# A change to a kernel

A Trainium2 kernel in raw Bass. Each change is traced through the code before it is run; then its result is given, and at the end why.

## The inputs

From the reference program:

~~~python
kernel_name = 'mk_perceiver_d1_seqx_r4_e1e522'
~~~

The reference program's inputs, by name, type and shape:

~~~text
x: float32 [64, 64, 256]
ctx_768: float32 [64, 256, 192]
L0_xattn_Wv: float32 [128, 256]
L0_xattn_bv: float32 [128]
L0_xattn_Wt: float32 [128, 192]
L0_xattn_bt: float32 [128]
L0_attn_wq: float32 [256, 256]
L0_attn_bq: float32 [256]
L0_attn_wk: float32 [256, 256]
L0_attn_bk: float32 [256]
L0_attn_wv: float32 [256, 256]
L0_attn_bv: float32 [256]
L0_attn_wo: float32 [256, 256]
L0_attn_bo: float32 [256]
L0_ffn_router_w: float32 [256, 14]
L0_ffn_w1: float32 [14, 256, 512]
L0_ffn_b1: float32 [14, 512]
L0_ffn_w2: float32 [14, 512, 256]
L0_ffn_b2: float32 [14, 256]
~~~

## The kernel

This version passes the check below. Parts that the changes do not touch are left out, as marked.

~~~python
from contextlib import ExitStack
import numpy as np
import concourse.bass as bass
from concourse import mybir
F32 = mybir.dt.float32
BF16 = mybir.dt.bfloat16
U32 = mybir.dt.uint32
I32 = mybir.dt.int32
ALU = mybir.AluOpType
ACT = mybir.ActivationFunctionType
AX = mybir.AxisListType
P = 128
B, S, D = 64, 64, 256
SC, DC, H = 256, 192, 128
NH, HD = 16, 16
E, F = 14, 512
NTOK = B * S
NT = NTOK // P
# ... lines 19 to 23 left out
HC = P // HD
NPAIR = NH // 2
RG = P // 2
HG = RG // HD
VW = 2 * (HD + 1)
# ... lines 29 to 32 left out
REGION = NTOK + P
PAD0 = 8
REC = 264
R_RSTD, R_MEAN, R_VAR, R_PROB, R_TOK = D, D + 1, D + 2, D + 3, D + 4
NOWHERE = 1 << 20
LN_EPS, ATT_EPS, COS_EPS = 1e-5, 1e-8, 1e-8
ZEROED, CONSTS = 4, 12
LO, HI = 8, 28
RING, RLO, RHI = 8, 12, 28
RESTS = 12
TURN = 4
GROUP = 4
# ... lines 45 to 50 left out
def need(engine, semaphore, value, most=None):
    if isinstance(value, int):
        if value <= 0:
            return
        if most is not None:
            value = min(value, most)
    engine.wait_ge(semaphore, value)
def run_steps(engine, step, first, last, lo=LO, hi=HI, turn=TURN):
    for i in range(first, lo):
# ... lines 60 to 65 left out
def live(t):
    return not isinstance(t, int) or 0 <= t < NT
def paired(t):
    return not isinstance(t, int) or 0 <= t < NB
def run_slots(engine, step, first, last, used_tab, begin=0):
    run_steps(engine, lambda i, k: step(i, k, (0, EVEN)), begin, EVEN + last, HEAD + 1, EVEN - 4, RECS)
    used = engine.value_load(used_tab[0:1, 0:1], min_val=0, max_val=NSLOT)
    with engine.If(used > EVEN):
        for i in range(EVEN + first, NSLOT + last):
# ... lines 75 to 77 left out
def arrivals(t, slot, ring, each):
    if isinstance(t, int):
        return each * (t // ring + 1)
    return (t - slot) * (each // ring) + each
def build(nc, x, ctxT, wvT, wtT, xb, wqT, wkT, avT, woT, bq, bk, bv, bo, boc, woN, routerT, w1, w2, b1T, b2, out):
    routed = nc.dram_tensor("routed", ((E + 1) * REGION, REC), F32).ap()
    ctx = ExitStack()
    with ctx:
        def sb(name, shape, dtype=F32):
            return ctx.enter_context(nc.sbuf_tensor(name, shape, dtype))
        def sem(name):
            return ctx.enter_context(nc.semaphore(name))
# ... lines 90 to 142 left out
        vd = arena[:, 8192:8192 + 4 * NPAIR * VW].rearrange("p (s b n j) -> p s b n j", s=2, b=2, n=NPAIR)
# ... lines 144 to 155 left out
        xn = sb("xn", [P, 2, D])
        xnT = sb("xnT", [P, 2, D])
        stats = sb("stats", [P, 2, 6])
        mv = sb("mv", [P, 2, 2, 2])
        mean = sb("mean", [P, NT])
        vareps = sb("vareps", [P, NT])
        rstd = sb("rstd", [P, NT])
# ... lines 163 to 170 stand in the diff
        rsum = sb("rsum", [P, NH])
        o_n = sb("o_n", [P, D])
        ov = sb("ov", [P, D])
        dot = sb("dot", [P, NH])
        coef = sb("coef", [P, NH])
        along = sb("along", [P, D])
        o_f = sb("o_f", [P, 2, D])
# ... lines 178 to 180 left out
        rec = sb("rec", [P, RING, REC])
# ... lines 182 to 191 left out
        lcs = sb("lcs", [P, GROUP, E])
        expl = sb("expl", [P, GROUP, E])
        lsum = sb("lsum", [P, GROUP])
        ranked = sb("ranked", [P, GROUP, E])
        rank = sb("rank", [P, GROUP])
        posf = sb("posf", [P, GROUP])
        pos = sb("pos", [P, RING, 1], U32)
# ... lines 199 to 218 left out
            return psum[:, n * 512:n * 512 + width]
        fold = bank(1)[:, 400:400 + 4 * E].rearrange("p (n e) -> p n e", e=E)
        def turn_bank(t):
            return bank(5 if isinstance(t, int) and t < 2 else 1, D)
        def hid_bank(p):
            return bank(4 * (1 - p))
        def t_bank(p, b):
# ... lines 226 to 232 stand in the diff
        y_out = [sem(f"y_out{n}") for n in range(4)]
        names = """
            first_made
            mask_made wv_in wt_in xb_in ctx_head_in consts_in zeroed consts_made vd_ones w2_in b2_in pads_out
# ... lines 237 to 243 stand in the diff
            lmax_ok lc_ok cand_ok arg_ok onehot_ok rank_psum ranked_ok rank_ok esum_ok earlier_ok
            lcs_ok expl_ok lsum_ok prob_ok token_ok
            posf_ok pos_ok head_psum head_ok count_psum plan columns_ok rows_psum plan_ok
            g_token g_xg g_xT_psum g_xT g_hT_psum g_hT g_y_psum g_ysum g_y
        """.split()
        s = {n: sem(n) for n in names}
        block = ctx.enter_context(nc.Block())
        @block.sync
        def _(sp):
# ... lines 253 to 256 left out
            def load_x(i, k):
                need(sp, x_in[k], arrivals(i - 4, k, 4, 16))
                sp.dma_start(tok[:, bass.ds(i * 2 * D, 2 * D)].rearrange("p (j d) -> p j d", j=2),
                             x[bass.ds(i * 2 * P, 2 * P), :].rearrange("(j p) d -> p j d", j=2)).then_inc(x_in[k], 16)
            def load_tokens(i, k):
                if isinstance(i, int) and i == 6:
                    for to, source in rest:
                        sp.dma_start(to, source).then_inc(s["consts_in"], 16)
                if isinstance(i, int) and i == 0:
                    load_x(0, 0)
                    sp.dma_start(ctx_in_sb[:, 0, 0:2 * SC], ctxT[0, :, 0:2 * SC]).then_inc(s["ctx_head_in"], 16)
                    load_x(1, 1)
                    sp.dma_start(ctx_in_sb[:, 0, 2 * SC:CW], ctxT[0, :, 2 * SC:CW]).then_inc(ctx_in[0], 16)
                else:
                    need(sp, s["t_psum"], i - 3)
                    sp.dma_start(ctx_in_sb[:, k], ctxT[bass.ds(i, 1)].rearrange("o p j -> (o p) j"))\
# ... lines 273 to 275 left out
            run_steps(sp, load_tokens, 0, NB, 8, 12)
            sp.wait_ge(s["consts_made"], CONSTS)
            sp.dma_start(routed.rearrange("(e r) c -> r e c", r=REGION)[0:P],
                         pad_rec[:, :].unsqueeze(1).broadcast_to([P, E + 1, REC])).then_inc(s["pads_out"], 16)
            sp.wait_ge(s["zeroed"], ZEROED)
            def attention_moves(i, k):
                p = k % 2
                if isinstance(i, int) and i == LO - 1:
                    sp.wait_ge(s["cos_sbuf"], NB)
                if live(i):
                    need(sp, s["s_psum"], i - 1)
                if isinstance(i, int) and i >= LO + W2N:
                    sp.wait_ge(s["x3_ok"], E)
                    for e in range(2 * (i - LO - W2N), min(2 * (i - LO - W2N) + 2, E)):
                        sp.dma_start(b2_s[:, e * D:(e + 1) * D], b2[e:e + 1, :].broadcast_to([P, D]))\
                            .then_inc(s["b2_in"], 16)
# ... lines 292 to 303 stand in the diff
                    for r in range(RING):
                        sp.wait_ge(rec_out[r], arrivals(NT - RING + r, r, RING, 16))
                e = sp.value_load(expert_tab[0:1, bass.ds(i, 1)], min_val=0, max_val=E - 1)
                at = sp.value_load(base_tab[0:1, bass.ds(i, 1)], min_val=0, max_val=E * REGION)
                def load_record():
                    need(sp, s["g_y"], i - RECS + 1)
                    need(sp, s["g_token"], i - RECS + 1)
                    sp.dma_start(slot_rec[:, k, :], routed[bass.ds(at, P), :]).then_inc(rec_in[k], 16)
                def load_w1():
                    need(sp, s["g_hT_psum"], i - 3)
                    sp.dma_start(w1_s[:, k % 4, :], w1[bass.ds(e, 1)].rearrange("o p j -> (o p) j"))\
# ... lines 315 to 321 left out
                if isinstance(i, int) and i == part[1] - 1:
                    for t in range(i - 3, i + 1):
                        sp.wait_ge(y_out[t % 4], arrivals(t, t % 4, 4, 16))
            run_steps(sp, attention_moves, 0, NT - 1, LO, LO + W2N)
            sp.wait_ge(s["head_ok"], 2)
            sp.wait_ge(s["pads_out"], 16)
            for r in range(RING):
                sp.wait_ge(rec_out[r], arrivals(HEADT - RING + r, r, RING, 16))
            load_slot(0, 0, (0, EVEN))
            attention_moves(NT - 1, (NT - 1) % TURN)
            run_slots(sp, load_slot, 0, 0, used_tab, 1)
        @block.gpsimd
        def _(pool):
# ... lines 335 to 339 left out
            def later_consts(i):
                if 4 <= i < 6:
                    half = 2 * NPAIR * VW
                    pool.memset(arena[:, 8192 + (i - 4) * half:8192 + (i - 3) * half], 0.0).then_inc(s["zeroed"], 1)
                    pool.memset((rec, pad_rec)[i - 4][:], 0.0).then_inc(s["zeroed"], 1)
                elif i == 6:
                    for tile, value in ((before16, 1.0), (zero_u, 0), (ones16, 1.0), (earlier, 1.0)):
                        pool.memset(tile[:], value).then_inc(s["consts_made"], 1)
                    pool.wait_ge(s["consts_made"], 4)
# ... lines 349 to 354 stand in the diff
                    pool.affine_select(out=head_of[:, :, :], in_=head_of[:, :, :], compare_op=ALU.is_gt, fill=0.0, base=1,
                                       pattern=[[-HD, HG], [-RG, 2]], channel_multiplier=1).then_inc(s["mask_made"], 1)
                    pool.wait_ge(s["mask_made"], 2)
                    pool.affine_select(out=head_of[:, :, :], in_=head_of[:, :, :], compare_op=ALU.is_gt, fill=0.0, base=HD,
                                       pattern=[[HD, HG], [RG, 2]], channel_multiplier=-1).then_inc(s["mask_made"], 1)
                    pool.wait_ge(s["mask_made"], 3)
                    pool.tensor_tensor(head_mask[:, :], head_of[:, :, 0], head_of[:, :, 1], ALU.add)\
                        .then_inc(s["mask_made"], 1)
                elif i == 7:
                    for tile, step, base, row in ((iota_e, 1, -E, 0), (region0, REGION, -P, 0), (slot_no, 0, -HEAD, 1),
# ... lines 365 to 370 left out
            def context_step(j, k):
                n, p, q = j + 4, k % 2, k % 2
                if paired(n):
                    need(pool, s["a_stats"], n + 1)
                    pool.tensor_tensor(pair_vareps[:, p], pair_mv[:, p, :, 1], eps[:, :].broadcast_to([P, 2]), ALU.add)\
# ... lines 376 to 381 left out
                if paired(b):
                    pair = bass.ds(b * 2, 2)
                    need(pool, s["stats_ok"], b + 1)
                    pool.tensor_tensor(vareps[:, pair], mv[:, 1 - p, :, 1], eps[:, :].broadcast_to([P, 2]), ALU.add)\
# ... lines 386 to 391 left out
                    pool.tensor_tensor(std[:, pair], vareps[:, pair], rstd[:, pair], ALU.mult).then_inc(s["std_ok"], 1)
                if paired(j):
                    need(pool, s["cos_sbuf"], j + 1)
                    both = tok[:, bass.ds(j * 2 * D, 2 * D)]
                    pool.tensor_tensor(both, both, cos[:, q, :], ALU.add).then_inc(s["tok_sum"], 1)
                if isinstance(j, int) and -2 <= j < 6:
                    later_consts(j + 2)
            def attention_step(i, k):
# ... lines 400 to 403 left out
                def settled(x, r):
                    grouped = x + GROUP - r % GROUP
                    need(pool, s["pos_ok"], grouped)
                    need(pool, s["prob_ok"], grouped)
                    need(pool, s["token_ok"], grouped)
                    need(pool, s["rstd3_ok"], grouped)
                def send(x, r):
                    if isinstance(x, int):
                        settled(x, r)
                    pool.indirect_dma_start(out=routed, out_offset=bass.IndirectOffsetOnAxis(ap=pos[:, r, :], axis=0),
                                            in_=rec[:, r, :], in_offset=None).then_inc(rec_out[r], 16)
                if not isinstance(x, int):
                    settled(x, (k - 9) % RING)
                if live(y):
                    need(pool, s["on_ok"], y + 1)
                    pool.tensor_tensor(ov[:, :], o_n[:, :], v_s[:, (k - 3) % 4, :], ALU.mult).then_inc(s["ov_ok"], 1)
                if live(y):
                    need(pool, s["coef_ok"], y + 1)
                    v_y = v_s[:, (k - 3) % 4, :].rearrange("p (h d) -> p h d", h=NH)
                    pool.tensor_tensor(along[:, :].rearrange("p (h d) -> p h d", h=NH), v_y,
                                       coef[:, :].unsqueeze(2).broadcast_to([P, NH, HD]), ALU.mult)\
                        .then_inc(s["along_ok"], 1)
                if live(w) and k % GROUP == GROUP - 1:
                    r = slice((k - 7) % RING, (k - 7) % RING + GROUP)
                    need(pool, s["stats3_ok"], w + 1)
                    pool.tensor_tensor(vareps3[:, :], rec[:, r, R_VAR], eps[:, :].broadcast_to([P, GROUP]), ALU.add)\
                        .then_inc(s["vareps3_ok"], GROUP)
                    pool.tensor_copy(rec[:, r, R_TOK].bitcast(U32), token_ids[:, bass.ds(w - 3, GROUP)])\
                        .then_inc(s["token_ok"], GROUP)
                    need(pool, s["vareps3_ok"], w + 1)
                    pool.tensor_tensor(rec[:, r, R_RSTD], vareps3[:, :], mhalf[:, :].broadcast_to([P, GROUP]), ALU.pow)\
                        .then_inc(s["rstd3_ok"], GROUP)
                if live(i):
                    need(pool, s["xn_ok"], i + 1)
                    pool.tensor_tensor(rows(i), rows(i), bo_s[:, :], ALU.add).then_inc(s["bo_added"], 1)
                for x in sent:
# ... lines 440 to 447 stand in the diff
            pool.wait_ge(s["consts_made"], CONSTS)
            attention_step(0, 0)
            context_step(NB - 1, NB - 1)
            attention_step(1, 1)
            context_step(NB, NB)
            run_steps(pool, attention_step, 2, NT + 2, RLO, RHI, RING)
            def expert_step(i, k, part):
# ... lines 455 to 458 left out
                if within(t, part):
                    need(pool, rec_in[n], arrivals(t, n, RECS, 16))
                    if not isinstance(t, int) or t >= 4:
                        need(pool, y_out[r], arrivals(t - 4, r, 4, 16))
                    pool.tensor_tensor(token_of[:, r, :], slot_rec[:, n, R_TOK:R_TOK + 1].bitcast(U32), zero_u[:, :],
                                       ALU.add).then_inc(s["g_token"], 1)
                if not within(i, part):
                    return
                if isinstance(i, int) and i == HEAD:
                    for n in range(HEAD - 3, HEAD):
                        pool.wait_ge(y_out[n % 4], arrivals(n, n % 4, 4, 16))
# ... lines 470 to 475 left out
            send = attention_step(NT + 2, 2)
            for x in range(HEADT, HEADT + 3):
                send(x, x % RING)
            slot_step(0)
            send(HEADT + 3, (HEADT + 3) % RING)
            slot_step(1)
            attention_step(NT + 3, 3)
            slot_step(2)
            for x in range(NT - GROUP, NT - 2):
                send(x, x % RING)
            slot_step(3)
            for x in range(NT - 2, NT):
                send(x, x % RING)
            run_slots(pool, expert_step, -1, 0, used_tab, 4)
        @block.vector
        def _(dve):
            dve.wait_ge(s["first_made"], 5)
            def ones_of_values():
                dve.wait_ge(s["zeroed"], ZEROED)
                for q in range(2):
                    for b in range(2):
                        dve.memset(vd[0:S, q, b, :, HD:HD + 1], 1.0).then_inc(s["vd_ones"], 1)
                        dve.memset(vd[S:P, q, b, :, VW - 1:VW], 1.0).then_inc(s["vd_ones"], 1)
                dve.memset(ends[:, :, :], 0.0).then_inc(s["vd_ones"], 1)
            def context_step(j, k):
                v, t, n = j + 1, j + 3, j + 4
                p, q = (k + 1) % 2, k % 2
                def normalise():
                    need(dve, s["a_rstd"], t + 1)
                    need(dve, s["a_xT_psum"], t - 1)
                    for h in range(2):
                        made = dve.tensor_scalar(pair_xn[:, p, h * D:(h + 1) * D], rows(t * 2 + h), pair_mv[:, p, h, 0:1],
                                                 pair_rstd[:, p, h:h + 1], ALU.subtract, ALU.mult)
# ... lines 509 to 512 left out
                if paired(n):
                    need(dve, x_in[k], arrivals(n, k, 4, 16))
# ... lines 515 to 531 left out
                if paired(j):
# ... lines 533 to 535 left out
                    for h in range(2):
                        kept = dve.tensor_scalar(norm[:, q, h * SC:(h + 1) * SC], bank(2)[:, h * SC:(h + 1) * SC],
                                                 vnorm[:, q, h:h + 1], COS_EPS ** 2, ALU.mult, ALU.max)
# ... lines 539 to 551 left out
                if isinstance(v, int) and v == NB - 3:
                    dve.wait_ge(s["consts_in"], 16 * RESTS)
                    dve.wait_ge(s["csum_psum"], 1)
                    dve.scalar_tensor_tensor(av_s[:, :, D:DX], fold[:, 0:1, :].broadcast_to([P, KC, E]), -1.0 / D,
                                             rt_s[:, :, :], ALU.mult, ALU.add).then_inc(s["centre_ok"], 1)
                    dve.wait_ge(s["centre_ok"], 1)
                    dve.tensor_tensor(bor_s[:, :, :], av_s[:, :, D:DX],
                                      boc_s[:, :].unsqueeze(2).broadcast_to([P, KC, E]), ALU.mult).then_inc(s["bor_ok"], 1)
                if isinstance(v, int) and v == NB - 2:
                    dve.wait_ge(s["fold_psum"], 1)
                    dve.tensor_copy(wo_s[:, :, D:DX], fold[:, 1:1 + KC, :]).then_inc(s["fold_ok"], 1)
                    dve.tensor_copy(lbias[:, :], fold[:, 3, :]).then_inc(s["fold_ok"], 1)
                    dve.wait_ge(s["fold_ok"], 2)
                if paired(j):
                    need(dve, s["norms_inv"], j + 1)
                    need(dve, s["tok_sum"], j - 1)
                    dve.scalar_tensor_tensor(cos[:, q, :], rnorm[:, q, :], LOG_SCALE ** 0.5, bank(3), ALU.mult, ALU.mult)\
# ... lines 569 to 575 stand in the diff
                r = (k - 4) % RING
# ... lines 577 to 587 stand in the diff
                    return column.unsqueeze(2).broadcast_to([P, GROUP, E])
                experts = iota_e[:, :].unsqueeze(1).broadcast_to([P, GROUP, E])
                if live(y):
                    need(dve, s["o_psum"], y + 1)
                    dve.reciprocal(rsum[:, :], o_ps[:, :, HD]).then_inc(s["rsum_ok"], 1)
                if "counts" in aside:
                    aside["counts"]()
                if live(w):
                    need(dve, s["wo_psum"], w + 1)
                    need(dve, s["bo_added"], w + 1)
                    if not isinstance(w, int) or w >= RING:
                        need(dve, rec_out[r], arrivals(w - RING, r, RING, 16))
                    dve.tensor_tensor(rec[:, r, 0:D], bank(6, D), rows(w), ALU.add).then_inc(s["x3_ok"], 1)
                    need(dve, s["l1_ok"], w + 1)
                    dve.tensor_tensor(logit[:, k % GROUP, :], bank(6)[:, D:DX], l1[:, k % GROUP, :], ALU.add)\
                        .then_inc(s["logit_ok"], 1)
                if live(y):
                    need(dve, s["rsum_ok"], y + 1)
                    dve.tensor_tensor(o_n[:, :].rearrange("p (h d) -> p h d", h=NH), o_ps[:, :, 0:HD],
                                      rsum[:, :].unsqueeze(2).broadcast_to([P, NH, HD]), ALU.mult)\
                        .then_inc(s["on_ok"], 1)
                if live(w):
                    need(dve, s["x3_ok"], w + 1)
                    dve.bn_stats(stats3[:, :], rec[:, r, 0:D]).then_inc(s["stats3_raw"], 1)
                if gather:
                    need(dve, s["logit_ok"], w + 1)
                    dve.tensor_reduce(lmax[:, :], logit[:, :, :], AX.X, ALU.max).then_inc(s["lmax_ok"], GROUP)
                if live(w):
                    need(dve, s["stats3_raw"], w + 1)
                def normalise(t, p):
# ... lines 618 to 620 left out
                    dve.tensor_scalar(xn[:, p, :], rows(t), mean[:, bass.ds(t, 1)], rstd[:, bass.ds(t, 1)],
                                      ALU.subtract, ALU.mult).then_inc(s["xn_ok"], 1)
# ... lines 623 to 628 left out
                if scales:
                    need(dve, s["rstd3_ok"], of_last)
                    need(dve, s["expl_ok"], of_last - GROUP)
                    dve.tensor_tensor(lcs[:, :, :], lc[:, :, :], each(rec[:, done, R_RSTD]), ALU.mult)\
                        .then_inc(s["lcs_ok"], GROUP)
                if ranks:
                    need(dve, s["rank_psum"], of_last)
                    dve.tensor_tensor(ranked[:, :, :], rank_ps, onehot[:, :, :], ALU.mult)\
                        .then_inc(s["ranked_ok"], GROUP)
                if gather:
# ... lines 639 to 645 stand in the diff
                    aside["weighing"]()
                if live(y):
                    need(dve, s["ov_ok"], y + 1)
                    dve.tensor_reduce(dot[:, :], ov[:, :].rearrange("p (h d) -> p h d", h=NH), AX.X, ALU.add)\
                        .then_inc(s["dot_ok"], 1)
                if settle:
                    need(dve, s["ranked_ok"], of_last)
                    dve.tensor_reduce(rank[:, :], ranked[:, :, :], AX.X, ALU.add).then_inc(s["rank_ok"], GROUP)
                if gather:
                    need(dve, s["lc_ok"], of_group)
                    dve.scalar_tensor_tensor(cand[:, :, :], lc[:, :, :], 0.0, experts, ALU.is_ge, ALU.mult)\
                        .then_inc(s["cand_ok"], GROUP)
                if live(y):
                    need(dve, s["dot_ok"], y + 1)
                    need(dve, s["rvv_ok"], y + 1)
                    dve.tensor_tensor(coef[:, :], dot[:, :], rvv[:, (k - 3) % 4, :], ALU.mult).then_inc(s["coef_ok"], 1)
# ... lines 662 to 674 stand in the diff
                        .then_inc(s["posf_ok"], GROUP)
                if gather:
# ... lines 677 to 684 stand in the diff
                    dve.tensor_tensor(v_s[:, k % 4, :], bank(6, D), bv_s[:, :], ALU.add).then_inc(s["val_ok"], 1)
                if "finish" in aside:
                    aside["finish"]()
                if live(y):
# ... lines 689 to 716 stand in the diff
                if live(u):
                    need(dve, s["smax_ok"], u + 1)
                    need(dve, s["pT_psum"], u - 1)
                    if isinstance(u, int) and u == 0:
                        dve.wait_ge(s["tok_sum"], NB)
                    dve.tensor_tensor(prob[:, (k - 1) % 2, :].rearrange("p (h j) -> p h j", h=NH), s_ps,
                                      smax[:, :].unsqueeze(2).broadcast_to([P, NH, S]), ALU.subtract)\
                        .then_inc(s["centred"], 1)
            run_steps(dve, context_step, -4, NB - 3, 6, 10)
            attention_step(-1, 3)
# ... lines 727 to 729 left out
            attention_step(0, 0)
            context_step(NB - 1, NB - 1)
            attention_step(1, 1)
            context_step(NB, NB)
            done = [0]
            def plan(instruction):
                done[0] += 1
                instruction.then_inc(s["plan"], 1)
            def settle():
                dve.wait_ge(s["plan"], done[0])
            def sums_of(row):
                at, reach = 0, 1
                while reach < E:
                    plan(dve.tensor_tensor(ends[:, 1 - at, PAD0:], ends[:, at, PAD0:], ends[:, at, PAD0 - reach:-reach],
                                           ALU.add))
                    settle()
# ... lines 746 to 748 left out
            def head_counts():
                dve.wait_ge(s["head_psum"], 1)
                plan(dve.tensor_scalar(counts[:, :], count, -float(P), None, ALU.add))
            def head_plan():
                settle()
                plan(dve.tensor_copy(plan_i[:, :], counts[:, :]))
                settle()
                plan(dve.tensor_scalar(plan_i[:, :], plan_i[:, :], 7, None, ALU.arith_shift_right))
                settle()
                plan(dve.tensor_copy(ends[:, 0, PAD0:], plan_i[:, :]))
                settle()
                plan(dve.tensor_scalar(growth[:, :], ends[:, 0, PAD0:], -float(P), float(REGION), ALU.mult, ALU.add))
                settle()
                at = sums_of(ends)
                plan(dve.tensor_scalar(taken[:, :], ends[:, at, PAD0:], float(HEAD), None, ALU.min))
# ... lines 764 to 766 left out
                settle()
            def head_tables():
                plan(dve.tensor_reduce(expert_head[:, :], passed_head[:, :, :], AX.X, ALU.add))
                plan(dve.tensor_tensor(risen_head[:, :, :], passed_head[:, :, :],
                                       growth[0:1, :].unsqueeze(1).broadcast_to([1, HEAD, E]), ALU.mult))
                settle()
                dve.tensor_copy(expert_tab[:, 0:HEAD], expert_head[:, :]).then_inc(s["head_ok"], 1)
                plan(dve.tensor_reduce(base_head[:, :], risen_head[:, :, :], AX.X, ALU.add))
                settle()
                plan(dve.scalar_tensor_tensor(base_head[:, :], slot_row[0:1, :], float(P), base_head[:, :],
                                              ALU.mult, ALU.add))
                settle()
                dve.tensor_copy(base_tab[:, 0:HEAD], base_head[:, :]).then_inc(s["head_ok"], 1)
            def plan_counts():
                dve.wait_ge(s["count_psum"], 1)
                plan(dve.tensor_scalar(counts[:, :], count, -1.0, None, ALU.add))
                plan(dve.tensor_tensor(origin[:, 0:E], count, region0[0:NSLOT, :], ALU.add))
                plan(dve.memset(origin[:, E:E + 1], float(E * REGION + P * NSLOT)))
                settle()
                plan(dve.tensor_copy(plan_i[:, :], counts[:, :]))
                settle()
                plan(dve.tensor_scalar(plan_i[:, :], plan_i[:, :], 7, None, ALU.arith_shift_right))
                settle()
                plan(dve.tensor_copy(ends[:, 0, PAD0:], plan_i[:, :]))
                settle()
                return sums_of(ends)
            def plan_slots(at):
# ... lines 794 to 796 left out
                settle()
                plan(dve.scalar_tensor_tensor(origin[:, 0:E], ends[:, at, PAD0 - 1:-1], float(P), origin[:, 0:E],
                                              ALU.mult, ALU.add))
                plan(dve.tensor_scalar(passed[:, :], ends[:, at, PAD0:], slot_no[0:NSLOT, :], None, ALU.is_le))
                settle()
                plan(dve.tensor_tensor(rise[:, :], origin[:, 1:E + 1], origin[:, 0:E], ALU.subtract))
                plan(dve.tensor_reduce(slot_e[:, :], passed[:, :], AX.X, ALU.add))
                settle()
                plan(dve.tensor_tensor(risen[:, :], passed[:, :], rise[:, :], ALU.mult))
                plan(dve.tensor_scalar(slot_e[:, :], slot_e[:, :], float(E - 1), None, ALU.min))
                settle()
                plan(dve.tensor_reduce(slot_b[:, :], risen[:, :], AX.X, ALU.add))
                settle()
                plan(dve.tensor_scalar(slot_b[:, :], slot_b[:, :], origin[:, 0:1], slot_off[0:NSLOT, :], ALU.add, ALU.add))
                settle()
                dve.tensor_scalar(slot_b[:, :], slot_b[:, :], float(E * REGION), None, ALU.min)\
# ... lines 813 to 817 left out
            def normalise_slot(t, r):
                need(dve, rec_in[r], arrivals(t, r, RECS, 16))
                need(dve, s["g_xT_psum"], t - 1)
                dve.tensor_scalar(xg[:, r % 2, :], slot_rec[:, r, 0:D], slot_rec[:, r, R_MEAN:R_MEAN + 1],
                                  slot_rec[:, r, R_RSTD:R_RSTD + 1], ALU.subtract, ALU.mult).then_inc(s["g_xg"], 1)
            def finish_slot(u, r):
# ... lines 824 to 826 left out
                dve.tensor_tensor(ysum[:, p, :], bank(2 + p, D), b2_s[:, bass.ds(e * D, D)], ALU.add)\
                    .then_inc(s["g_ysum"], 1)
                need(dve, s["g_ysum"], u + 1)
                if not isinstance(u, int) or u >= 4:
                    need(dve, y_out[q], arrivals(u - 4, q, 4, 16))
                dve.scalar_tensor_tensor(yout[:, q, :], ysum[:, p, :], slot_rec[:, r, R_PROB:R_PROB + 1],
                                         slot_rec[:, r, 0:D], ALU.mult, ALU.add).then_inc(s["g_y"], 1)
            run_steps(dve, attention_step, 2, HEADT + 5, RLO, RHI, RING)
            dve.wait_ge(s["vd_ones"], 9)
            attention_step(HEADT + 5, 5, aside=(("counts", head_counts),))
            head_plan()
            attention_step(HEADT + 6, 6)
            head_tables()
            attention_step(HEADT + 7, 7)
            normalise_slot(0, 0)
            attention_step(NT, 0, ("tile", "ranked"), aside=(("between", lambda: normalise_slot(1, 1)),))
            def scales_of_group():
                attention_step(NT, 0, ("lcs",))
# ... lines 845 to 851 stand in the diff
            dve.wait_ge(s["b2_in"], 16 * E)
            finish_slot(0, 0)
            finish_slot(1, 1)
            attention_step(NT + 3, 3)
            normalise_slot(5, 5)
            finish_slot(2, 2)
            attention_step(NT + 4, 4, ("ranked",))
            attention_step(NT + 4, 4, ("lcs",))
            attention_step(NT + 4, 4, ("routes",))
            normalise_slot(6, 6)
            finish_slot(3, 3)
            attention_step(NT + 4, 4, ("probs",))
            at = plan_counts()
            normalise_slot(7, 7)
# ... lines 866 to 869 left out
            def expert_step(i, k, part):
                t, u = i + 1, i - 1
                if within(t, part):
                    normalise_slot(t, (k + 1) % RECS)
# ... lines 874 to 877 left out
        def _(act):
# ... lines 879 to 882 left out
            def context_step(i, k):
# ... lines 884 to 897 left out
                if paired(n):
                    need(act, s["a_xT_psum"], n + 1)
                    need(act, s["v_psum"], n - 1)
                    act.activation(pair_xnT[:, q, :], bank(0), ACT.Copy).then_inc(s["a_xT"], 1)
                if isinstance(n, int) and n == NB:
                    attention_step(-1, 3)
# ... lines 904 to 908 left out
            def copy_probabilities(v, p):
                need(act, s["pT_psum"], v + 1)
                need(act, s["o_psum"], v - 1)
                act.activation(probT[:, p, :], psum[:, 1024:2048], ACT.Copy).then_inc(s["pT_ok"], 1)
            def route_exponents(z):
                need(act, s["lcs_ok"], z + 1)
                need(act, s["lsum_ok"], z - 3)
                act.activation(expl[:, :, :], lcs[:, :, :], ACT.Exp).then_inc(s["expl_ok"], GROUP)
            def copy_output(y, q):
                need(act, s["oT_psum"], y + 1)
                need(act, s["wo_psum"], y - 1)
                act.activation(oT[:, q, :], bank(5, D), ACT.Copy).then_inc(s["oT_ok"], 1)
            def exponentiate(u, q):
# ... lines 922 to 934 stand in the diff
                p, t, u, v, y, z = k % 2, i + 1, i - 1, i - 2, i - 3, i - 5
                if live(i):
                    need(act, s["qk_psum"], i + 1)
                    for c in range(KC):
                        last = act.activation(kT[:, p, c * P:(c + 1) * P], bank(4)[:, c * P:(c + 1) * P],
                                              ACT.Identity, bias=bk_s[:, c:c + 1])
                    last.then_inc(s["k_ok"], 1)
                if live(v):
                    copy_probabilities(v, p)
                if live(z) and k % GROUP == 0:
                    route_exponents(z)
                if live(i):
                    need(act, s["s_psum"], i - 1)
                    for c in range(KC):
                        last = act.activation(qT[:, p, c * P:(c + 1) * P], bank(4)[:, (KC + c) * P:(KC + c + 1) * P],
                                              ACT.Identity, bias=bq_s[:, c:c + 1])
                    last.then_inc(s["q_ok"], 1)
                if live(y):
                    copy_output(y, (k - 3) % 2)
                def spread_keys(places):
                    for g in places:
                        last = act.activation(kd[:, p, :, :, g * S:(g + 1) * S],
                                              kT[:, p, :].rearrange("p (c b j) -> p c b j", c=KC, b=2), ACT.Copy,
                                              scale=head_mask[:, g:g + 1])
                    return last
                if live(i):
                    need(act, s["k_ok"], i + 1)
                    spread_keys((0, 1))
                if live(t):
                    need(act, s["xT_psum"], t + 1)
                    need(act, s["val_psum"], t - 1)
                    act.activation(xnT[:, 1 - p, :], bank(5, D), ACT.Copy).then_inc(s["xT_ok"], 1)
                if live(i):
                    spread_keys((2, 3)).then_inc(s["kd_ok"], 1)
                if live(u):
                    exponentiate(u, (k - 1) % 2)
                if live(u):
                    spread_values(u, (k - 1) % 2, (k - 1) % 4)
# ... lines 973 to 976 left out
            act.wait_ge(s["mask_made"], 4)
            attention_step(0, 0)
            context_step(NB + 1, NB + 1)
            run_steps(act, attention_step, 1, NT, RLO)
            def copy_slot(t, q):
                need(act, s["g_xT_psum"], t + 1)
                need(act, s["g_hT_psum"], t - 1)
                act.activation(xgT[:, q, :], turn_bank(t), ACT.Copy).then_inc(s["g_xT"], 1)
# ... lines 985 to 1033 left out
        def _(pe):
# ... lines 1035 to 1041 left out
            def context_step(i, k):
                t, p, n, u, q = i, k % 2, i + 1, i - 1, (k - 1) % 2
                if paired(t):
# ... lines 1045 to 1047 left out
                    else:
                        need(pe, ctx_in[k], arrivals(t, k, 4, 16))
# ... lines 1050 to 1075 left out
                if isinstance(n, int) and n == NB:
                    pe.wait_ge(s["t_sbuf"], NB - 1)
                    attention_step(-1, 3)
                if paired(t):
                    for b in range(2):
                        r = slice(b * CB, (b + 1) * CB)
                        mm = pe.matmul(t_bank(p, b), wt_s[r, 1, :], ctx_in_sb[r, k, 4 * SC:CW], start=False, stop=True)
                    mm.then_inc(s["t_psum"], 1)
                if paired(u):
                    need(pe, s["t_sbuf"], u + 1)
                    need(pe, s["cos_sbuf"], u)
                    for b in range(2):
                        h = slice(b * S, (b + 1) * S)
                        pe.matmul(bank(2)[h, :], ones[:, h], tsq[:, q, b * 2 * SC:(b + 1) * 2 * SC], start=True, stop=True)
                    for j in range(2):
                        for b in range(2):
                            h = slice(b * S, (b + 1) * S)
                            mm = pe.matmul(bank(3)[h, j * SC:(j + 1) * SC], vT[:, q, j * P + b * S:j * P + (b + 1) * S],
# ... lines 1094 to 1114 left out
            def turn_probabilities(v, p):
                need(pe, s["exp_ok"], v + 1)
                need(pe, s["pT_ok"], v)
# ... lines 1118 to 1120 left out
                mm.then_inc(s["pT_psum"], 1)
# ... lines 1122 to 1139 left out
            def weigh_values(v, p):
                need(pe, s["pT_ok"], v + 1)
                need(pe, s["vd_ok"], v + 1)
                need(pe, s["on_ok"], v)
                for n in range(NPAIR):
                    for b in range(2):
                        h = slice(b * S, (b + 1) * S)
                        mm = pe.matmul(bank(7)[h, n * VW:(n + 1) * VW], probT[:, p, n * P + b * S:n * P + (b + 1) * S],
                                       vd[:, p, b, n, :], start=True, stop=True)
# ... lines 1149 to 1156 left out
            def attention_step(i, k):
                p, t, u, v, y, w = k % 2, i + 1, i - 1, i - 2, i - 3, i - 4
                def scores(c):
                    q = (k - 1) % 2
                    for b in range(2):
                        h = slice(b * S, (b + 1) * S)
                        for g in range(2):
                            r = slice(g * RG, (g + 1) * RG)
                            mm = pe.matmul(bank(g)[h, c * HG * S:(c + 1) * HG * S],
                                           qT[r, q, c * P + b * S:c * P + (b + 1) * S], kd[r, q, c, b, :],
                                           start=True, stop=True)
                    return mm
                def before_scores():
                    if live(u):
                        q = (k - 1) % 2
                        need(pe, s["q_ok"], u + 1)
                        need(pe, s["kd_ok"], u + 1)
                        need(pe, s["centred"], u)
                def all_scores():
                    if live(u):
                        scores(0)
                        scores(1).then_inc(s["s_psum"], 1)
# ... lines 1179 to 1196 left out
                if live(i):
# ... lines 1198 to 1204 left out
                    mm.then_inc(s["val_psum"], 1)
# ... lines 1206 to 1235 left out
            attention_step(0, 0)
            context_step(NB, NB)
            pe.wait_ge(s["vnorm_sbuf"], NB)
            attention_step(1, 1)
            pe.wait_ge(s["cos_sbuf"], NB)
            run_steps(pe, attention_step, 2, NT + 1)
            def expert_of(u):
                return pe.value_load(expert_tab[0:1, bass.ds(u, 1)], min_val=0, max_val=E - 1)
            def first_layer(i, r):
# ... lines 1245 to 1247 left out
                need(pe, w1_in[r], arrivals(i, r, 4, 16))
# ... lines 1249 to 1276 left out
            pe.wait_ge(s["centred"], NT)
# ... lines 1278 to 1329 left out
def rows_first(a, parts):
    n = a.shape[0] // parts
    return np.ascontiguousarray(a.reshape(parts, n, a.shape[1]).transpose(1, 0, 2))
def columns(a):
    return np.ascontiguousarray(a.reshape(-1, P).T)
def in_order(a):
    n = a.reshape(KC, 2, HG, HD, -1).transpose(1, 0, 2, 3, 4)
# ... lines 1337 to 1367 left out
def kernel(**inputs):
# ... lines 1369 to 1376 left out
    return result.results[0]["out"].reshape(B, S, D)
~~~

## The check

Each version is built for the chip and then run in the instruction-level simulator with its race detector on. The run must end, and the outputs must be finite and agree with the reference within bounds. A version can fail by a data race, a semaphore race, a deadlock, NaN or inf, wrong values, a read of memory that it has not written, or a refusal by the build. The simulator fills memory that was never written with NaN and refuses most reads of bytes that still belong to an earlier tile.

## Change 1, to the kernel above

~~~diff
--- before.py
+++ after.py
@@ -163,8 +163,7 @@
         qT = sb("qT", [P, 2, KC * P])
         kT = sb("kT", [P, 2, KC * P])
         v_s = sb("v_s", [P, 4, D])
-        v_swap = sb("v_swap", [P, 2, D])
-        vv = sb("vv", [P, D])
+        vv = sb("vv", [P, NH, HD + 1])
         vvsum = sb("vvsum", [P, NH])
         rvv = sb("rvv", [P, 4, NH])
         smax = sb("smax", [P, NH])
@@ -226,7 +225,6 @@
             return bank(4 + 2 * p + b)
         x_in = [sem(f"x_in{n}") for n in range(4)]
         ctx_in = [sem(f"ctx_in{n}") for n in range(4)]
-        swap_in = [sem(f"swap_in{n}") for n in range(2)]
         rec_out = [sem(f"rec_out{n}") for n in range(RING)]
         rec_in = [sem(f"rec_in{n}") for n in range(RECS)]
         w1_in = [sem(f"w1_in{n}") for n in range(4)]
@@ -237,7 +235,7 @@
             a_stats_raw a_stats a_vareps a_rstd a_xn a_xT_psum a_xT t_psum t_sbuf v_psum v_sbuf
             vnorm_psum vnorm_sbuf dots_psum norms_kept norms_log norms_inv cos_sbuf tok_sum
             stats_raw stats_ok vareps_ok rstd_ok xn_ok xT_psum xT_ok qk_psum k_ok q_ok
-            val_psum val_ok vv_ok vvsum_raw rvv_raw rvv_ok vd_ok kd_ok s_psum smax_ok centred exp_ok pT_psum pT_ok
+            val_psum val_ok vv_ok vvsum_ok rvv_ok vd_ok kd_ok s_psum smax_ok centred exp_ok pT_psum pT_ok
             o_psum rsum_ok on_ok ov_ok dot_ok coef_ok along_ok of_ok oT_psum oT_ok wo_psum x3_ok
             bo_added stats3_raw stats3_ok vareps3_ok rstd3_ok std_ok l1_ok logit_ok
             csum_psum centre_ok bor_ok fold_psum fold_ok
@@ -292,12 +290,6 @@
                 if not isinstance(i, int):
                     sp.dma_start(w2_s[:, bass.ds((i - LO) * W2C, W2C)],
                                  w2[bass.ds(i - LO, 1)].rearrange("o p j -> (o p) j")).then_inc(s["w2_in"], 16)
-                if live(i):
-                    need(sp, s["val_ok"], i + 1)
-                    need(sp, s["vd_ok"], i - 1)
-                    for b in range(2):
-                        sp.dma_start(v_swap[(1 - b) * S:(2 - b) * S, p, :], v_s[b * S:(b + 1) * S, k, :])\
-                            .then_inc(swap_in[p], 16)
             def load_slot(i, k, part):
                 if isinstance(i, int) and i == HEAD:
                     sp.wait_ge(s["plan_ok"], 3)
@@ -349,6 +341,8 @@
                     pool.affine_select(out=before16[:, :], in_=before16[:, :], compare_op=ALU.is_gt, fill=0.0, base=0,
                                        pattern=[[1, P]], channel_multiplier=-1).then_inc(s["consts_made"], 1)
                     pool.iota(token_ids[:, :], [[P, NT]], base=0, channel_multiplier=1).then_inc(s["consts_made"], 1)
+                elif i == 3:
+                    pool.memset(vv[:, :, HD], ATT_EPS).then_inc(s["mask_made"], 1)
                 elif i == 2:
                     pool.memset(head_of[:, :, :], 1.0).then_inc(s["mask_made"], 1)
                     pool.wait_ge(s["mask_made"], 1)
@@ -440,8 +434,9 @@
                     send(x, x % RING if isinstance(x, int) else (k - 9) % RING)
                 if live(i):
                     need(pool, s["val_ok"], i + 1)
-                    need(pool, s["vvsum_raw"], i)
-                    pool.tensor_tensor(vv[:, :], v_s[:, k % 4, :], v_s[:, k % 4, :], ALU.mult).then_inc(s["vv_ok"], 1)
+                    need(pool, s["vvsum_ok"], i)
+                    v_i = v_s[:, k % 4, :].rearrange("p (h d) -> p h d", h=NH)
+                    pool.tensor_tensor(vv[:, :, 0:HD], v_i, v_i, ALU.mult).then_inc(s["vv_ok"], 1)
                 return send
             run_steps(pool, context_step, -4, NB - 1, 6, 10)
             pool.wait_ge(s["consts_in"], 16 * RESTS)
@@ -569,7 +564,7 @@
                         .then_inc(s["cos_sbuf"], 1)
                 if isinstance(j, int) and j == NB - 4:
                     ones_of_values()
-            def attention_step(i, k, parts=("tile", "ranked", "lcs", "routes", "probs"), aside=()):
+            def attention_step(i, k, parts=("tile", "ranked", "lcs", "sums", "late"), aside=()):
                 t, u, y, w, z = i + 1, i - 1, i - 3, i - 4, i - 5
                 if "tile" not in parts:
                     u = y = w = NT
@@ -577,11 +572,14 @@
                 gather = live(w) and k % GROUP == GROUP - 1
                 settle = live(z) and k % GROUP == 0
                 ranks, scales = settle and "ranked" in parts, settle and "lcs" in parts
-                settle, shares = settle and "routes" in parts, settle and "probs" in parts
+                late = live(i - 6) and k % GROUP == 1 and "late" in parts
+                sums = settle and ("sums" in parts or "routes" in parts)
+                settle, shares = late or settle and "routes" in parts, late or settle and "probs" in parts
                 aside = dict(aside)
-                done = slice(k % RING, k % RING + GROUP)
+                first = (k - k % GROUP) % RING
+                done = slice(first, first + GROUP)
                 of_group = i - 3
-                of_last = i - 4
+                of_last = i - 4 - k % GROUP
                 o_ps = bank(7, NH * (HD + 1)).rearrange("p (h d) -> p h d", h=NH)
                 rank_ps = bank(7)[:, 400:400 + GROUP * E].rearrange("p (t e) -> p t e", t=GROUP)
                 def each(column):
@@ -639,7 +637,7 @@
                     need(dve, s["lmax_ok"], of_group)
                     dve.tensor_tensor(lc[:, :, :], logit[:, :, :], each(lmax[:, :]), ALU.subtract)\
                         .then_inc(s["lc_ok"], GROUP)
-                if settle:
+                if sums:
                     dve.tensor_reduce(esum[:, :], onehot[:, :, :].rearrange("p t e -> p e t"), AX.X, ALU.add)\
                         .then_inc(s["esum_ok"], GROUP)
                 if "weighing" in aside:
@@ -662,13 +660,12 @@
                 if gather:
                     need(dve, s["cand_ok"], of_group)
                     dve.tensor_reduce(arg[:, :], cand[:, :, :], AX.X, ALU.min).then_inc(s["arg_ok"], GROUP)
-                if settle:
+                if sums:
                     need(dve, s["esum_ok"], of_last)
                     dve.tensor_tensor(earlier[:, :], earlier[:, :], esum[:, :], ALU.add).then_inc(s["earlier_ok"], GROUP)
                 if live(u):
                     need(dve, s["vv_ok"], u + 1)
-                    dve.tensor_reduce(vvsum[:, :], vv[:, :].rearrange("p (h d) -> p h d", h=NH), AX.X, ALU.add)\
-                        .then_inc(s["vvsum_raw"], 1)
+                    dve.tensor_reduce(vvsum[:, :], vv[:, :, :], AX.X, ALU.add).then_inc(s["vvsum_ok"], 1)
                 if settle:
                     need(dve, s["rank_ok"], of_last)
                     dve.scalar_tensor_tensor(posf[:, :], arg[:, :], float(REGION), rank[:, :], ALU.mult, ALU.add)\
@@ -677,8 +674,18 @@
                     need(dve, s["arg_ok"], of_group)
                     dve.tensor_tensor(onehot[:, :, :], experts, each(arg[:, :]), ALU.is_equal)\
                         .then_inc(s["onehot_ok"], GROUP)
+                if shares:
+                    need(dve, s["expl_ok"], of_last)
+                    dve.tensor_reduce(lsum[:, :], expl[:, :, :], AX.X, ALU.add).then_inc(s["lsum_ok"], GROUP)
                 if live(w):
                     dve.bn_aggr(rec[:, r, R_MEAN:R_MEAN + 2], stats3[:, :]).then_inc(s["stats3_ok"], 1)
+                if settle:
+                    need(dve, s["posf_ok"], of_last)
+                    dve.tensor_scalar(pos[:, done, 0], posf[:, :], float(E * REGION), None, ALU.add)\
+                        .then_inc(s["pos_ok"], GROUP)
+                if shares:
+                    need(dve, s["lsum_ok"], of_last)
+                    dve.reciprocal(rec[:, done, R_PROB], lsum[:, :]).then_inc(s["prob_ok"], GROUP)
                 if live(i):
                     need(dve, s["val_psum"], i + 1)
                     need(dve, s["along_ok"], i - 3)
@@ -689,28 +696,15 @@
                     need(dve, s["along_ok"], y + 1)
                     need(dve, s["oT_psum"], y - 1)
                     dve.tensor_tensor(o_f[:, (k - 3) % 2, :], o_n[:, :], along[:, :], ALU.subtract).then_inc(s["of_ok"], 1)
-                if shares:
-                    need(dve, s["expl_ok"], of_last)
-                    dve.tensor_reduce(lsum[:, :], expl[:, :, :], AX.X, ALU.add).then_inc(s["lsum_ok"], GROUP)
-                if settle:
-                    need(dve, s["posf_ok"], of_last)
-                    dve.tensor_scalar(pos[:, done, 0], posf[:, :], float(E * REGION), None, ALU.add)\
-                        .then_inc(s["pos_ok"], GROUP)
                 if live(i):
                     dve.scalar_tensor_tensor(l1[:, k % GROUP, :], bank(6)[:, D:DX], std[:, bass.ds(i, 1)], lbias[:, :],
                                              ALU.mult, ALU.add).then_inc(s["l1_ok"], 1)
-                if live(u):
-                    need(dve, s["vvsum_raw"], u + 1)
-                    dve.tensor_scalar(vvsum[:, :], vvsum[:, :], ATT_EPS, None, ALU.add).then_inc(s["rvv_raw"], 1)
                 s_ps = psum[:, 0:NH * S].rearrange("p (h j) -> p h j", h=NH)
                 if live(u):
                     need(dve, s["s_psum"], u + 1)
                     dve.tensor_reduce(smax[:, :], s_ps, AX.X, ALU.max).then_inc(s["smax_ok"], 1)
-                if shares:
-                    need(dve, s["lsum_ok"], of_last)
-                    dve.reciprocal(rec[:, done, R_PROB], lsum[:, :]).then_inc(s["prob_ok"], GROUP)
                 if live(u):
-                    need(dve, s["rvv_raw"], u + 1)
+                    need(dve, s["vvsum_ok"], u + 1)
                     dve.reciprocal(rvv[:, (k - 1) % 4, :], vvsum[:, :]).then_inc(s["rvv_ok"], 1)
                 if "between" in aside:
                     aside["between"]()
@@ -845,7 +839,7 @@
             def routes_of_group():
                 attention_step(NT, 0, ("routes",))
             scales_of_group()
-            attention_step(NT + 1, 1, aside=(("weighing", lambda: normalise_slot(2, 2)), ("finish", routes_of_group)))
+            attention_step(NT + 1, 1, ("tile",), aside=(("weighing", lambda: normalise_slot(2, 2)), ("finish", routes_of_group)))
             attention_step(NT, 0, ("probs",))
             normalise_slot(3, 3)
             attention_step(NT + 2, 2, aside=(("weighing", lambda: normalise_slot(4, 4)),))
@@ -922,13 +916,13 @@
                 need(act, s["centred"], u + 1)
                 act.activation(prob[:, q, :], prob[:, q, :], ACT.Exp, scale=HD ** -0.5).then_inc(s["exp_ok"], 1)
             def spread_values(u, q, r):
-                need(act, swap_in[q], arrivals(u, q, 2, 32))
+                need(act, s["val_ok"], u + 1)
                 need(act, s["o_psum"], u - 1)
                 def heads(tile, odd):
                     return tile.rearrange("p (n o d) -> p n o d", n=NPAIR, o=2)[:, :, odd]
                 act.activation(vd[0:S, q, 0, :, 0:HD], heads(v_s[0:S, r, :], 0), ACT.Copy)
-                act.activation(vd[S:P, q, 0, :, HD + 1:VW - 1], heads(v_swap[S:P, q, :], 1), ACT.Copy)
-                act.activation(vd[0:S, q, 1, :, 0:HD], heads(v_swap[0:S, q, :], 0), ACT.Copy)
+                act.activation(vd[S:P, q, 0, :, HD + 1:VW - 1], heads(v_s[0:S, r, :], 1), ACT.Copy)
+                act.activation(vd[0:S, q, 1, :, 0:HD], heads(v_s[S:P, r, :], 0), ACT.Copy)
                 act.activation(vd[S:P, q, 1, :, HD + 1:VW - 1], heads(v_s[S:P, r, :], 1), ACT.Copy)\
                     .then_inc(s["vd_ok"], 1)
             def attention_step(i, k):
~~~

### Trace

1. The diff, in order.
   - Buffers: `v_swap` goes. `vv` becomes `[P, NH, HD + 1]`.
   - Semaphores: `swap_in`, `vvsum_raw` and `rvv_raw` go; `vvsum_ok` arrives.
   - SP: the two swap DMAs go, with their `val_ok` and `vd_ok` waits.
   - Pool: at `i == 3` a memset of column 16 of `vv` to `ATT_EPS`, incrementing `mask_made`; the squares go to columns 0 to 15.
   - DVE: `settle` is split. `esum`/`earlier` stay at `k % GROUP == 0` under `sums`; `rank`, `posf`, `pos`, `lsum` and `prob` move to `late`, at `k % GROUP == 1`.
   - DVE: the epsilon add is dropped, and several blocks change place.
   - DVE tail: `attention_step(NT + 1, 1, ("tile",), ...)`.
   - ACT: `spread_values` reads `v_s` for all four copies.

2. Values of `spread_values`. Formerly `v_swap[S:P]` held `v_s[0:S]` and `v_swap[0:S]` held `v_s[S:P]`. The new sources are `v_s[0:S, r, :]` for odd heads of batch 0 and `v_s[S:P, r, :]` for even heads of batch 1: the same numbers. Each operand has one start partition, 0 or 64, and 64 rows. The Trainium skill does not say that ScalarE must write the partitions it reads; its Vector page treats input and output start quadrants as separate quantities.

3. Is `v_s[r]` overwritten while ACT reads it? The read waits on `val_ok` u+1. The slot is next written at step u+4 under `need(dve, s["along_ok"], i - 3)`, which is `along_ok` u+1. That follows `coef`, `dot`, `ov`, `on_ok` u+1 and `o_psum` u+1, and `weigh_values` waits on `vd_ok` u+1. The chain closes the reuse.

4. Removed SP waits. `need(sp, s["s_psum"], i - 1)` still paces the loop, and `cos_sbuf` NB still stands at step 7. For w2 at i = 8, `s_psum` 7 implies `centred` 6 through `before_scores`, and `centred` 1 already required `tok_sum` NB. Nothing printed shows another dependence on the removed waits.

5. `vv` column 16. The memset runs in `later_consts(3)`, on Pool, ahead of every square. DVE reads all 17 columns after `vv_ok` u+1, which a later Pool instruction raises. By the GPSIMD page of the Trainium skill each core takes its own 16 partitions and starts the next instruction after finishing its share, so completion of the square covers the memset on every core. Overwriting columns 0 to 15 waits on `vvsum_ok` i, meaning tiles 0 to i-1 are summed. The sum of 16 squares plus epsilon equals the old two-step value.

6. `mask_made`. The sequence at `i == 2` reaches 4, and the new memset makes it 5 afterwards on the same queue, so ACT's wait for 4 still covers `head_mask`. This place holds.

7. Late indices. At i = 13, k = 5: `first` = (5 - 1) % 8 = 4, `done` = 4 to 7, `of_last` = 13 - 4 - 1 = 8. At i = 12, k = 4: `first` = 4, `of_last` = 8. Both name the group of tiles 4 to 7. So `pos_ok` reaches 8 in DVE step 13, where it formerly did so in step 12.

8. Who waits for `pos_ok` 8, and when? In Pool's `attention_step` the lines defining `x` and `y` are left out, but the slots fix them. `v_s[:, (k - 3) % 4, :]` beside `on_ok` y+1 matches DVE's y = i - 3. The record slot `(k - 9) % RING` makes x congruent to i - 9 modulo 8. x = i - 1 cannot be settled yet, and x = i - 17 would starve DVE's wait on `rec_out` for tile w - 8 = i - 12. Hence x = i - 9.

9. Pool enters its symbolic steps at `RLO` = 12. At i = 12: x = 3, r = 3, `grouped` = 3 + 4 - 3 = 4, and `pos_ok` 4 was made in DVE step 9. At i = 13: x = 4, r = 4, `grouped` = 4 + 4 - 0 = 8. The line `if not isinstance(x, int): settled(x, (k - 9) % RING)` stands before the `ov` multiply. So Pool stops at `need(pool, s["pos_ok"], 8)` with `ov` for y = 10 unissued.

10. Can DVE deliver `pos_ok` 8 without that `ov`? DVE step 13 in code order has, under `if live(y)`, `need(dve, s["ov_ok"], y + 1)`, which is `ov_ok` 11, ahead of the `dot` reduction. Only later come `rank` (under the new `settle`), `coef`, `posf` and then `pos` with `pos_ok`. A wait on the DVE queue holds all that follows: the Trainium skill describes the VectorE and GpSimdE queues as strict FIFO.

11. Could `ov_ok` reach 11 some other way? It rises once per Pool step, for y = i - 3, so before step 13 it is 10. Could an integer x have spared the wait? `run_steps(pool, attention_step, 2, NT + 2, RLO, RHI, RING)` passes symbolic steps from 12 to 28, so step 13 takes the early `settled`. DVE waits for Pool's `ov` of tile 10; Pool waits for DVE's `pos` of tiles 4 to 7. The same early `settled` waits on `prob_ok` 8, also moved to step 13 after the `ov_ok` wait.

12. Integer steps before that, at i = 9: x = 0 is settled inside `send`, after `ov` and `along`. DVE step 9 receives `ov_ok` 7 and completes `pos_ok` 4. The first group therefore passes, and the cycle first closes at step 13.

13. The tail calls ask for "routes" and "probs" explicitly, and `sums` includes "routes"; step NT+1 with ("tile",) avoids a second late pass. These are reached only after the blocked loop.

14. Weighing: the value copies, epsilon column and index arithmetic hold. The moved `pos` and `prob` writes form a two-engine cycle independent of timing, in the first symbolic step with k % 4 == 1. The forecast is a hang; the only reservation is the unseen definition of `x`, which the ring slot fixes.

Verdict before the run: it deadlocks (chance of passing: 6 in 100).

### Result

The version deadlocked.

~~~text
DeadlockException: Deadlock detected!
simulate(): machine quiescent with 10 timeline(s) still parked — deadlock:
  Core 0: DVE waits for PL, PL waits for DVE.
  The program has branches, so an instruction said to be still to come may never run.
  Core 0: DVE is stuck at I-3323 (TensorReduce, kernel.py:647): ov_ok (Sem190) is 10 and must be >= 11. PL I-1653 (TensorTensor, kernel.py:413) adds 1 on each pass of its loop, and PL is stuck in that loop at I-1678; 14 more instructions would add to it.
  Core 0: PL is stuck at I-1678 (EventSemaphore, just before kernel.py:413): pos_ok (Sem228) is 4 and must be >= 8. DVE I-3337 (TensorScalarPtr, kernel.py:684) would add 4, but comes 12 instructions after I-3323, where DVE is stuck; 4 more instructions would add to it.
  Core 0: PE is stuck at I-7930 (Matmult, kernel.py:1034): of_ok (Sem194) is 10 and must be >= 11. DVE I-3272 (TensorTensor, kernel.py:698) adds 1 on each pass of its loop, and DVE is stuck in that loop at I-3323; 14 more instructions would add to it.
  Core 0: ACT is stuck at I-5450 (EventSemaphore, just before kernel.py:914): oT_psum (Sem195) is 10 and must be >= 11. PE I-7858 (Matmult, kernel.py:1034) adds 1 on each pass of its loop, and PE is stuck in that loop at I-7930; 10 more instructions would add to it.
  Core 0: SP is stuck at 
~~~

## Trying a fix

Steps 9 to 11 of the trace found this fault: DVE holds at `ov_ok` 10 of 11, while PL holds at `pos_ok` 4 of 8 just before its `ov` multiply. PE and ACT wait behind DVE; SP's line is cut. A repair can issue `ov` and `along` before that wait, keeping the late `pos`.

~~~diff
--- before.py
+++ after.py
@@ -407,6 +407,4 @@
                     pool.indirect_dma_start(out=routed, out_offset=bass.IndirectOffsetOnAxis(ap=pos[:, r, :], axis=0),
                                             in_=rec[:, r, :], in_offset=None).then_inc(rec_out[r], 16)
-                if not isinstance(x, int):
-                    settled(x, (k - 9) % RING)
                 if live(y):
                     need(pool, s["on_ok"], y + 1)
@@ -418,4 +416,6 @@
                                        coef[:, :].unsqueeze(2).broadcast_to([P, NH, HD]), ALU.mult)\
                         .then_inc(s["along_ok"], 1)
+                if not isinstance(x, int):
+                    settled(x, (k - 9) % RING)
                 if live(w) and k % GROUP == GROUP - 1:
                     r = slice((k - 7) % RING, (k - 7) % RING + GROUP)
~~~

In step 13 Pool now raises `ov_ok` 11 and `along_ok` 11 first. DVE then reaches `pos_ok` 8 and `prob_ok` 8, needing from Pool otherwise only `vv_ok` 13 of step 12. The wait still precedes the record sends and the `vareps3` write. The remaining risk is the left-out definition of `sent`: an integer step from 28 on that sends tiles 20 to 23 too early could meet the same late `pos` in another cycle. Chance of passing: 77 in 100.

The patched version passed the check.

The run confirms that `ov` and `along` ahead of the wait end the cycle; the patched version was not run on a chip. The patch cures the fault, keeps the late `pos` and `prob`, and drops no wait. "otherwise only `vv_ok` 13" is false: `need(dve, s["bo_added"], w + 1)` also asks for 10, raised in Pool step 9, and `need(dve, rec_out[r], arrivals(w - RING, r, RING, 16))` asks for the send of tile 1, which with x = i - 9 Pool issues in step 10. The forecast's risk over `sent` rested on left-out lines and did not show. By the printed lines the wait could also stand directly before `for x in sent:`; that place was not run.

## Why change 1 failed

The rule is that a queue must not wait for a value whose producer stands, on the other queue, behind a wait for something that the waiting queue has still to issue. It comes from the code and the message; the PSUM page of the Trainium skill states strict FIFO for the VectorE and GpSimdE queues. Before the change, DVE step 12 raised both counts that the early `settled` needed from DVE, `pos_ok` 8 and `prob_ok` 8. A chip would hang too (not run): the debugging page names unsatisfiable semaphore waits as a cause.

The trace in hindsight. Steps 9 to 11 decided the case, and they hold. Step 8 inferred x = i - 9 from the record slot because the definition is left out; the count that Pool was waiting for agrees with it. Step 4's doubt about the removed SP waits was only partly tested by the first run, but the patched version lacks those waits too and passes the check.

To carry over. When a change moves a semaphore increment to a later place in its queue, find where the other engine waits for that value, and check that nothing queued behind that wait is needed ahead of the increment's new place.
